# A change to a kernel

A Trainium2 kernel in Tile for eight cores. Each change is traced through the code before it is run; then its result is given, and at the end why.

## The inputs

From the reference program:

~~~python
kernel_name = 'mk_decoder_postln_d1_seqx_r8_b83754'
~~~

The reference program's inputs, by name, type and shape, before any split over the cores:

~~~text
x: bfloat16 [16, 128, 256]
ctx_512: bfloat16 [16, 128, 64]
L0_attn_conv_w: bfloat16 [8192, 1, 4]
L0_attn_w_qkv: bfloat16 [256, 8192]
L0_attn_w_z: bfloat16 [256, 4096]
L0_attn_w_b: bfloat16 [256, 32]
L0_attn_w_a: bfloat16 [256, 32]
L0_attn_w_out: bfloat16 [4096, 256]
L0_attn_dt_bias: bfloat16 [32]
L0_attn_A_log: bfloat16 [32]
L0_attn_norm_w: bfloat16 [128]
L0_ffn_Wr: bfloat16 [256, 7]
L0_ffn_br: bfloat16 [7]
L0_ffn_gate_bias: bfloat16 [7]
L0_ffn_Wup: bfloat16 [7, 256, 256]
L0_ffn_bup: bfloat16 [7, 256]
L0_ffn_Wgate: bfloat16 [7, 256, 256]
L0_ffn_bgate: bfloat16 [7, 256]
L0_ffn_Wdown: bfloat16 [7, 256, 256]
L0_ffn_bdown: bfloat16 [7, 256]
L0_ffn_Wsu: bfloat16 [256, 256]
L0_ffn_bsu: bfloat16 [256]
L0_ffn_Wsg: bfloat16 [256, 256]
L0_ffn_bsg: bfloat16 [256]
L0_ffn_Wsd: bfloat16 [256, 256]
L0_ffn_bsd: bfloat16 [256]
~~~

## The kernel

This version passes the check below. Parts that the changes do not touch are left out, as marked.

~~~python
import bisect
import math
from contextlib import ExitStack
import ml_dtypes
import numpy as np
import concourse.bass as bass
import concourse.tile as tile
from concourse import mybir
from concourse.kernels.custom_comms.mesh import (
    tile_mesh_allgather_device,
    tile_mesh_alltoall_device,
)
BF = mybir.dt.bfloat16
F32 = mybir.dt.float32
ACT = mybir.ActivationFunctionType
OP = mybir.AluOpType
AX = mybir.AxisListType
ALL8 = ("core_a", "core_b", "hbm")
GROUPS = [list(range(8))]
NB = 4
NH = 4
NU = NB * NH
def input_shard_spec():
    return {
        "ctx_512": (ALL8, None, None),
        "L0_attn_w_z": (None, ALL8),
        "L0_attn_w_b": (None, ALL8),
        "L0_attn_w_a": (None, ALL8),
        "L0_attn_w_out": (ALL8, None),
        "L0_attn_dt_bias": (ALL8,),
        "L0_attn_A_log": (ALL8,),
    }
def _const_table():
    cols = {}
    parts = []
    pos = 0
    def add(name, arr):
        nonlocal pos
        a = np.zeros((128, arr.shape[1]), np.float32)
        a[: arr.shape[0]] = arr
        cols[name] = (pos, arr.shape[1])
        parts.append(a)
        pos += arr.shape[1]
    i = np.arange(128)
    add("ident", np.eye(128))
    add("mneg", np.where(i[None, :] < i[:, None], -1e9, 0.0))
    r, c = i[:, None] % 32, np.arange(32)[None, :]
    add("irep", (r == c).astype(np.float32))
    for name, lo, hi in (("m8", 1, 8), ("mo", 8, 32)):
        m = (i[:, None] // hi == i[None, :] // hi) & (i[:, None] // lo != i[None, :] // lo)
        add(name, m.astype(np.float32))
    add("bd", (i[:, None] // 32 == i[None, :] // 32).astype(np.float32))
    add("p02", np.diag((i // 32 % 2 == 0).astype(np.float32)))
    add("p13", np.diag((i // 32 % 2 == 1).astype(np.float32)))
    z = np.zeros((128, 128))
    for g in range(4):
        for u in range(16):
            z[u // 4, 32 * g + u] = 1
    add("sel", z)
    z = np.zeros((128, 16, 128))
    for s in range(3):
        for u in range(16):
            z[32 * s + u, u] = 1
    ind = z.reshape(128, -1)
    add("nident", -np.eye(128))
    rep = np.zeros((64, 2, 128))
    for h in range(32):
        for d in range(8):
            rep[(h // 4) * 8 + d, h // 16, (h % 16) * 8 + d] = 1
    add("rep", rep.reshape(64, -1))
    add("hmask", (i[:, None] // 8 == np.arange(16)[None, :]).astype(np.float32))
    add("ones", np.ones((128, 1)))
    return np.concatenate(parts, 1).astype(ml_dtypes.bfloat16), ind.astype(ml_dtypes.bfloat16), cols
class Op:
    __slots__ = ("idx", "eng", "cost", "fn", "deps", "succ", "alloc", "free", "rel", "lat", "sets", "prio", "done", "start", "e")
class Lazy:
    def __init__(self, make, tag, bufs):
        self.make, self.tag, self.bufs, self.real = make, tag, bufs, None
    @property
    def t(self):
        if self.real is None:
            self.real = self.make()
        return self.real
class Plan:
    HOP = 120.0
    TABLE = 1283.0
    def __init__(self):
        self.ops = []
        self.writers = {}
        self.readers = {}
        self.users = {}
        self.first = {}
    def op(self, eng, fn, R=(), W=(), rel=0.0, lat=0.0, sets=None):
        o = Op()
        o.idx, o.cost, o.fn, o.rel, o.lat, o.sets = len(self.ops), dict(eng), fn, rel, lat, sets
        o.deps, o.succ, o.alloc, o.free, o.done, o.start, o.e = set(), [], [], [], None, None, None
        for k in R:
            if k in self.writers:
                o.deps.add(self.writers[k])
            self.readers.setdefault(k, set()).add(o.idx)
        for k in W:
            if k in self.writers:
                o.deps.add(self.writers[k])
            o.deps |= self.readers.get(k, set())
            self.writers[k] = o.idx
            self.readers[k] = set()
        o.deps.discard(o.idx)
        for k in list(R) + list(W):
            lz = k[0] if isinstance(k, tuple) else k
            if isinstance(lz, Lazy):
                if lz not in self.first:
                    self.first[lz] = o.idx
                    o.alloc.append(lz)
                self.users[lz] = self.users.get(lz, set()) | {o.idx}
        self.ops.append(o)
    def schedule(self):
        ops = self.ops
        n = len(ops)
        for o in ops:
            for d in o.deps:
                ops[d].succ.append(o.idx)
        soft = [[] for _ in range(n)]
        bytag = {}
        for lz in sorted(self.first, key=self.first.get):
            seq = bytag.setdefault(lz.tag, [])
            seq.append(lz)
            if lz.tag != "ps" and len(seq) > lz.bufs:
                for u in self.users[seq[-1 - lz.bufs]]:
                    if u < self.first[lz]:
                        soft[u].append(self.first[lz])
        turn = bytag
        for o in reversed(ops):
            c = min(o.cost.values()) + o.lat
            o.prio = c + max([ops[k].prio + self.HOP for k in o.succ + soft[o.idx]], default=0.0)
        left = {lz: len(u) for lz, u in self.users.items()}
        live = {}
        slots = {}
        need = [len(o.deps) for o in ops]
        at = [o.rel for o in ops]
        free = {e: 0.0 for e in "PADGS"}
        table = None
        ready = {o.idx for o in ops if not need[o.idx]}
        order = []
        while ready:
            best = None
            for k in ready:
                o = ops[k]
                t = at[k]
                ok = True
                for lz in o.alloc:
                    have = slots.setdefault(lz.tag, [0.0] * lz.bufs)
                    if not have or (lz.tag != "ps" and turn[lz.tag][0] is not lz):
                        ok = False
                        break
                    t = max(t, min(have))
                if not ok:
                    continue
                for e, c in o.cost.items():
                    st = max(t, free[e])
                    pen = 0.0
                    if e == "A" and o.sets and table not in o.sets:
                        pen = self.TABLE
                    key = (st + pen, -o.prio) if pen else (st, -o.prio)
                    cand = (key[0], key[1], k, e, st, c + pen)
                    if best is None or cand < best:
                        best = cand
            assert best is not None, f"no operation can be placed: {[(ops[k].idx, [z.tag for z in ops[k].alloc]) for k in ready][:40]}"
            t0 = best[0]
            _, _, k, e, st, c = best
            o = ops[k]
            for other in ready:
                if other == k:
                    continue
                q = ops[other]
                if q.prio <= o.prio or e not in q.cost:
                    continue
                t = at[other]
                ok = True
                for lz in q.alloc:
                    have = slots.setdefault(lz.tag, [0.0] * lz.bufs)
                    ok = ok and bool(have) and (lz.tag == "ps" or turn[lz.tag][0] is lz)
                    if have:
                        t = max(t, min(have))
                if not ok:
                    continue
                s2 = max(t, free[e])
                if e == "A" and q.sets and table not in q.sets:
                    continue
                if s2 <= st + 0.5 * c and min(q.cost, key=q.cost.get) == e:
                    k, o, st, c = other, q, s2, q.cost[e]
            ready.discard(k)
            if e == "A" and o.sets and table not in o.sets:
                table = min(o.sets)
            for lz in o.alloc:
                have = slots[lz.tag]
                have.remove(min(have))
                turn[lz.tag].remove(lz)
            end = st + c
            free[e] = end
            o.start, o.done, o.e = st, end, e
            order.append(o)
            for lz in {q[0] if isinstance(q, tuple) else q for q in self.touch(o)}:
                left[lz] -= 1
                live[lz] = max(live.get(lz, 0.0), end + o.lat)
                if left[lz] == 0:
                    slots[lz.tag].append(live[lz] + self.HOP)
            for m in o.succ:
                need[m] -= 1
                at[m] = max(at[m], end + o.lat + self.HOP)
                if need[m] == 0:
                    ready.add(m)
        assert len(order) == n, "operations left over"
        order.sort(key=lambda o: (o.start, o.idx))
        return order
    def touch(self, o):
        if not hasattr(self, "_touch"):
            self._touch = {}
            for lz, us in self.users.items():
                for u in us:
                    self._touch.setdefault(u, []).append(lz)
        return self._touch.get(o.idx, [])
    def run(self):
        for o in self.schedule():
            o.fn(o.e)
def kernel(tc, ins, outs):
    nc = tc.nc
    out = outs[0]
    with ExitStack() as es:
        cst = es.enter_context(tc.tile_pool(name="cst", bufs=1))
        wk = es.enter_context(tc.tile_pool(name="wk", bufs=1))
        ps = es.enter_context(tc.tile_pool(name="ps", bufs=1, space=bass.MemoryType.PSUM))
        uid = [0]
        def lazy(shape, dtype, tag, bufs=1, pool=None):
            uid[0] += 1
            name = f"{tag}_{uid[0]}"
            return Lazy(lambda: (pool or wk).tile(list(shape), dtype, tag=tag, bufs=bufs, name=name), tag, bufs)
        def psum(shape=(128, 512), dtype=F32):
            return lazy(shape, dtype, "ps", 8, ps)
        def one(shape, dtype, name):
            return cst.tile(list(shape), dtype, name=name)
        def mm(o, l, r, start, stop):
            nc.tensor.matmul(o, l, r, start=start, stop=stop, skip_group_check=True)
        def act(o, i, f=ACT.Copy, **kw):
            nc.scalar.activation(o, i, f, **kw)
        def tt(o, a, b, op=OP.mult, e="D"):
            (nc.gpsimd if e == "G" else nc.vector).tensor_tensor(o, a, b, op=op)
        def copy(e, o, i):
            if e == "A":
                nc.scalar.activation(o, i, ACT.Copy)
            else:
                (nc.gpsimd if e == "G" else nc.vector).tensor_copy(o, i)
        plan = Plan()
        op = plan.op
        EXP, SILU, LN, TANH = (0,), (18,), (5,), (0, 18)
# ... lines 255 to 258 left out
        C = one([128, table.shape[1]], BF, "consts")
        x = ins["x"]
        def gb(g):
            return (8 * (g % 2)) + (g // 2)
        xbt = lazy([128, 32, 128], BF, "pt")
        xb = xbt.t[:].rearrange("p (g b c) t -> p g b (c t)", g=4, b=4)
        def load_x(g):
            b0 = gb(g)
            nc.sync.dma_start(out=xb[:, g], in_=x[b0 : b0 + 7 : 2].rearrange("b t h -> t b h"))
# ... lines 268 to 274 left out
        def load_w(m, o, base, n):
            nc.sync.dma_start(out=wq[:, :, o : o + n], in_=wqkv[:, :, bass.ds(pid * n + base, n)])
            src = cvw[bass.ds(pid * n + base, n), :, :].rearrange("(m p) o s -> p m (o s)", p=128)
            nc.sync.dma_start(out=cwb[:, m : m + n // 128, :], in_=src)
        ctx = one([128, 2, 64], BF, "ctx")
        nc.scalar.dma_start(out=ctx[:], in_=ins["ctx_512"].rearrange("b t c -> t b c"))
# ... lines 281 to 286 left out
        for k, nm in enumerate(("L0_attn_dt_bias", "L0_attn_A_log")):
            nc.scalar.dma_start(out=rowc[0:4, k : k + 1], in_=ins[nm][:].unsqueeze(1))
        load_x(1)
        load_w(2, 256, 2048, 256)
# ... lines 291 to 293 left out
        RH = one([128, NU, 128], BF, "RH")
# ... lines 295 to 300 left out
        nw = one([128, 1], BF, "nw")
        nc.sync.dma_start(out=nw[:], in_=ins["L0_attn_norm_w"][:].unsqueeze(1))
        xown = one([128, 2, 256], BF, "xown")
        nc.sync.dma_start(out=xown[:], in_=x[bass.ds(pid * 2, 2)].rearrange("b t h -> t b h"))
# ... lines 305 to 317 left out
        for k, (nm, sh) in enumerate((("bgate", "bsg"), ("bdown", "bsd"), ("bup", "bsu"))):
            nc.gpsimd.dma_start(out=bgd[0:7, k], in_=ins["L0_ffn_" + nm][:, :])
            nc.gpsimd.dma_start(out=bgd[7:8, k], in_=ins["L0_ffn_" + sh][:].unsqueeze(0))
        wrb = one([128, 2, 7], BF, "wrb")
        nc.gpsimd.dma_start(out=wrb[:], in_=ins["L0_ffn_Wr"].rearrange("(k p) c -> p k c", p=128))
        brb = one([128, 2, 8], BF, "brb")
        nc.vector.memset(brb[:], 0.0)
        for k, nm in enumerate(("L0_ffn_br", "L0_ffn_gate_bias")):
            nc.gpsimd.dma_start(out=brb[:, k, 0:7], in_=ins[nm][:].unsqueeze(0).broadcast_to([128, 7]))
        def cc(name):
            o, n = col[name]
            return C[:, o : o + n]
        ident = cc("ident")
        irep = cc("irep")
        def bc(ap, n):
            return ap.unsqueeze(1).broadcast_to([ap.shape[0], n, ap.shape[1]])
        nident = cc("nident")
        def pick(u, k=128, src=None):
            return (ident if src is None else src)[0:k, u : u + 1].broadcast_to([k, 128])
        half = one([128, 8], F32, "half")
# ... lines 338 to 342 left out
        U = []
# ... lines 344 to 347 left out
        PL = []
# ... lines 349 to 354 left out
        nc.vector.memset(va[:], 1.0)
        def stage(pcost, pfn, ecost, efn, R=(), Re=(), dst=(), shape=(128, 512), dtype=F32, rel=0.0, sets=None):
            p = psum(shape, dtype)
            lz = [k for k in dst if isinstance(k[0] if isinstance(k, tuple) else k, Lazy)]
            op({"P": pcost}, lambda e: pfn(p.t), R=R, W=[p] + lz, rel=rel)
            op(ecost, lambda e: efn(e, p.t), R=[p] + list(Re), W=list(dst), sets=sets)
            return p
        xT = one([128, 2, 4, 512], BF, "xT")
        XREL = (11000.0, 15000.0, 16300.0, 17900.0)
        def transpose_x(g):
            for k in range(2):
                def pe(p, k=k):
                    for b in range(4):
                        nc.tensor.transpose(p[:, b], xb[:, g, b, 128 * k : 128 * k + 128], ident)
                stage(
                    430, pe, {"D": 331, "A": 478},
                    lambda e, p, k=k: copy(e, xT[:, k, g], p[:].rearrange("p b t -> p (b t)")),
                    R=[xbt], dst=[("xT", g)] if k else [("xT0", g)], shape=(128, 4, 128), dtype=BF, rel=XREL[g],
                )
        def X(g):
            return [("xT0", g), ("xT", g)]
        rowf = one([128, 2], F32, "rowf")
        cwf = one([128, 8, 4], F32, "cwf")
        dg = one([128, 8, 4, 128], BF, "dg")
        def diag(m, rel):
            def f(e):
                for s in range(4):
                    nc.vector.tensor_scalar(dg[:, m, s], ident, cwf[:, m, s : s + 1], None, op0=OP.mult)
            op({"D": 652}, f, R=[("cwf", m // 2 * 2 if m < 4 else 4)], W=[("dg", m)], rel=rel)
        def taps(m, n, rel):
            op({"D": 85}, lambda e: nc.vector.tensor_copy(cwf[:, m : m + n], cwb[:, m : m + n]), W=[("cwf", m)], rel=rel)
        XS = [one([128, 8, 128], BF, f"XS{k}") for k in range(2)]
        MS = [(one([128, 8, 128], BF, f"M64{k}"), one([128, 8, 128], BF, f"M128{k}")) for k in range(3)]
        def zeros():
            for k in range(3):
                for n in range(2):
                    op({"G": 881, "D": 300}, lambda e, k=k, n=n: (nc.gpsimd if e == "G" else nc.vector).memset(MS[k][n][:], 0.0), W=[("MS", k)], rel=17000.0)
            for k in range(2):
                op({"G": 881, "D": 300}, lambda e, k=k: (nc.gpsimd if e == "G" else nc.vector).memset(XS[k][0:64], 0.0), W=[("XS", k)], rel=17000.0)
# ... lines 394 to 396 left out
        def rows():
            def ex(e, p):
                act(rowf[:, 1:2], p[:, 1:2], ACT.Exp)
                act(rowf[:, 0:1], p[:, 0:1])
            stage(30, lambda p: mm(p[:], cc("sel"), rowc[:], True, True), {"A": 300}, ex, dst=["rowf"], shape=(128, 2), rel=13500.0, sets=EXP)
        def gates():
# ... lines 403 to 406 left out
            def WA():
                return WAl.t[:].rearrange("p a b c -> p (a b c)")[:, 0:3584].rearrange("p (w k b c) -> p w k b c", w=2, k=2, b=4)
            op({"G": 3015, "D": 1000}, lambda e: (nc.gpsimd if e == "G" else nc.vector).memset(WAl.t[:], 0.0), W=[WAl])
            def fill(e):
                for b in range(4):
                    nc.gpsimd.tensor_copy(WA()[:, :, :, b, 96 + b : 96 + b + 13 : 4], wab[:])
            op({"G": 560}, fill, W=[WAl], rel=13500.0)
            for w in range(2):
                def pe(p, w=w):
                    n = 0
                    for g in range(4):
                        for b in range(4):
                            for k in range(2):
                                r = xT[:, k, g, 128 * b : 128 * b + 128]
                                mm(p[:], WA()[:, w, k, b, 96 - 32 * g : 224 - 32 * g], r, n == 0, n == 31)
                                n += 1
                def ev(e, p, w=w):
                    ab = abl.t[:].rearrange("p (w t) -> p w t", w=2)
                    if w == 0:
                        nc.vector.tensor_scalar(ab[:, 0], p[:], rowf[:, 0:1], None, op0=OP.add)
                    else:
                        nc.vector.tensor_scalar(ab[:, 1], p[:], -1.0, None, op0=OP.mult)
# ... lines 429 to 433 left out
            def chain(e):
                nc.vector.scalar_tensor_tensor(spf, abl.t[:], 0.0, spf, op0=OP.max, op1=OP.subtract)
                gg, G = gl.t[:, 0:128], gl.t[:, 128:256]
                nc.vector.tensor_scalar(gg, sp[:, 0], rowf[:, 1:2], -1.0, op0=OP.mult, op1=OP.mult)
                nc.vector.tensor_tensor_scan(G, onesf[:], gg, 0.0, op0=OP.mult, op1=OP.add)
                nc.vector.scalar_tensor_tensor(ll.t[:, 0:128], sp[:, 1], -1.0, G, op0=OP.mult, op1=OP.subtract)
            op({"D": 1500}, chain, R=[(abl, 0), (abl, 1), "rowf"], W=["sp", gl, ll])
            def split3(dst, src, tmp):
                nc.vector.tensor_copy(dst[0][:], src)
                tt(tmp, src, dst[0][:], OP.subtract)
                nc.vector.tensor_copy(dst[1][:], tmp)
                tt(dst[2][:], tmp, dst[1][:], OP.subtract)
# ... lines 446 to 448 left out
                def put(e, g=g):
                    for s in range(3):
                        nc.vector.tensor_copy(PL[g][32 * s : 32 * s + 16], Ps[s][32 * g : 32 * g + 16])
# ... lines 452 to 454 left out
        def load_rows(g):
            def f(e):
                for k in range(3):
                    nc.sync.dma_start(out=RH[96 + k : 97 + k], in_=Gs[k][32 * g : 32 * g + 16])
            op({"S": 1600}, f, R=["Gs"], W=["RH"], lat=1900.0, rel=19000.0)
        wof = one([128, 4, 256], BF, "wof")
        nwf = one([128, 1], F32, "nwf")
        def out_weights():
            def f(e):
                nc.vector.tensor_copy(nwf[:], nw[:])
                nc.vector.tensor_scalar(wof[:], wo, nwf[:, 0:1], None, op0=OP.mult)
            op({"D": 600}, f, R=[wot], W=["wof"], rel=23000.0)
        st = [dict() for _ in range(4)]
        ucnt = [0]
        WREL = {4: 13200.0, 2: 15300.0, 0: 16700.0}
        def upsample(g, m):
# ... lines 471 to 473 left out
            def pe(p):
                for k in range(2):
                    mm(p[:], wq[:, k, 128 * m : 128 * m + 128], xT[:, k, g], k == 0, k == 1)
            stage(
                526, pe, {"A": 478, "D": 598},
                lambda e, p: copy(e, u[:, :, 4:132], p[:].rearrange("p (b t) -> p b t", b=4)),
                R=X(g) + [("U", i)], dst=[("U", i)], rel=WREL[4 if m >= 4 else m // 2 * 2],
            )
            return u, ("U", i)
        def conv_v(g):
            v = lazy([128, 4, 512], BF, "v", 3)
            st[g]["v"] = v
            for h in range(4):
                u, uk = upsample(g, 4 + h)
                def pe(p, u=u, h=h):
                    for b in range(4):
                        for s in range(4):
                            mm(p[:, b], u[:, b, 1 + s : 129 + s], dg[:, 4 + h, s], s == 0, s == 3)
                stage(
                    1060, pe, {"A": 478},
                    lambda e, p, h=h: act(v.t[:, :, 128 * h : 128 * h + 128], p[:], ACT.Silu),
                    R=[uk, ("dg", 4 + h)], dst=[(v, h)], shape=(128, 4, 128), sets=SILU,
                )
        def conv_qk(g):
            S = st[g]
# ... lines 499 to 501 left out
            for pair in ((2, 3), (0, 1)):
                for m in pair:
                    u, uk = upsample(g, m)
                    def pe(p, u=u, m=m):
                        for s in range(4):
                            mm(p[:], dg[:, m, s], u[:, :, 1 + s : 129 + s], s == 0, s == 3)
                    stage(1052, pe, {"A": 478}, lambda e, p, m=m: act(qk.t[:, m], p[:], ACT.Silu), R=[uk, ("dg", m)], dst=[(qk, m)], sets=SILU)
                    sq = sqs[m] = lazy([128, 512], BF, "sq", 2)
                    op({"D": 335}, lambda e, m=m, sq=sq: tt(sq.t[:], qk.t[:, m], qk.t[:, m]), R=[(qk, m)], W=[sq])
                def sums(p, pair=pair):
                    for j, m in enumerate(pair):
                        for b in range(4):
                            mm(p[:, j, b : b + 1], sqs[m].t[:, 128 * b : 128 * b + 128], cc("ones"), True, True)
                if pair[0] == 2:
                    ss, cp, cn = (one([128, 2, 4], F32, f"{n}{g}") for n in ("ss", "cp", "cn"))
                    def ev(e, p):
                        nc.vector.tensor_scalar(ss[:], p[:], 1e-6, None, op0=OP.add)
                        nc.vector.reciprocal(cp[:], ss[:])
                        nc.vector.tensor_scalar(cn[:], cp[:], -1.0, None, op0=OP.mult)
                    stage(100, sums, {"D": 500}, ev, R=[sqs[2], sqs[3]], dst=[("cp", g)], shape=(128, 2, 4))
                    rt = one([128, 8], F32, f"rt{g}")
                    op({"G": 1619}, lambda e: tt(rt[:], ss[:].rearrange("p k b -> p (k b)"), half[:], OP.pow, e="G"), R=[("cp", g)], W=[("rt", g)])
                    S["cp"], S["cn"], S["rt"] = cp, cn, rt
                else:
                    qe = one([128, 2, 4], F32, f"qe{g}")
                    S["qe"] = qe
                    stage(
                        100, sums, {"D": 75},
                        lambda e, p: nc.vector.tensor_scalar(qe[:], p[:], 1.28e-4, 1.28e-10, op0=OP.mult, op1=OP.add),
                        R=[sqs[0], sqs[1]], dst=[("qe", g)], shape=(128, 2, 4),
                    )
        def decay(g):
            S = st[g]
            S["D"] = []
            for h in range(4):
                D = lazy([128, 4, 128], BF, "D", 4)
                def pe(p, h=h):
                    mm(p[:], PL[g][:], RH[:, 4 * h : 4 * h + 4], True, False)
                    mm(p[:], ident, bc(cc("mneg"), 4), False, True)
                stage(526, pe, {"A": 478}, lambda e, p, D=D: act(D.t[:], p[:], ACT.Exp), R=["RH", ("PL", g)], dst=[D], shape=(128, 4, 128), sets=EXP)
                S["D"].append(D)
            if g < 3:
                load_rows(g + 1)
        def scores(g):
            S = st[g]
            qk = S["qk"]
            S["M"], S["AT"] = [], []
            def cbc(t, kh):
                return t[:, kh].unsqueeze(2).broadcast_to([128, 4, 128])
            for kh in range(2):
                kk = lazy([128, 4, 128], BF, "kk", 2)
                def pe(p, kh=kh):
                    for b in range(4):
                        kb = qk.t[:, 2 + kh, 128 * b : 128 * b + 128]
                        mm(p[:, b], kb, kb, True, True)
                stage(264, pe, {"D": 602}, lambda e, p, kh=kh, kk=kk: tt(kk.t[:], p[:], cbc(S["cn"], kh)), R=[(qk, 2 + kh)], Re=[("cp", g)], dst=[kk], shape=(128, 4, 128))
                m8 = lazy([128, 8, 128], BF, "m8", 3)
                mo = lazy([128, 8, 128], BF, "mo", 3)
                mi = (2 * g + kh) % 3
                for nm, dst in (("m8", m8), ("mo", mo)):
                    kx = lazy([128, 4, 128], BF, "k" + nm, 2)
                    op({"D": 335}, lambda e, kk=kk, kx=kx, nm=nm: tt(kx.t[:], kk.t[:], bc(cc(nm), 4)), R=[kk], W=[kx])
                    for j in range(2):
                        D = S["D"][2 * kh + j]
                        op({"D": 335}, lambda e, j=j, D=D, dst=dst, kx=kx: tt(dst.t[:, 4 * j : 4 * j + 4], D.t[:], kx.t[:]), R=[D, kx], W=[(dst, j)])
                for j in range(2):
                    D = S["D"][2 * kh + j]
                    js = slice(4 * j, 4 * j + 4)
                    def f64(e, j=j, D=D, kk=kk, js=js, mi=mi):
                        for a in (0, 64):
                            c = slice(a + 32, a + 64)
                            tt(MS[mi][0][a : a + 32, js, c], D.t[a : a + 32, :, c], kk.t[a : a + 32, :, c], e="G")
                    def f128(e, j=j, D=D, kk=kk, js=js, mi=mi):
                        tt(MS[mi][1][0:64, js, 64:128], D.t[0:64, :, 64:128], kk.t[0:64, :, 64:128], e="G")
                    op({"G": 780}, f64, R=[D, kk], W=[("M64", mi, j)])
                    op({"G": 640}, f128, R=[D, kk], W=[("M128", mi, j)])
                S["M"].append((m8, mo, mi))
            for kh in range(2):
                kq = lazy([128, 4, 128], BF, "kq", 1)
                def pe(p, kh=kh):
                    for b in range(4):
                        c = slice(128 * b, 128 * b + 128)
                        mm(p[:, b], qk.t[:, 2 + kh, c], qk.t[:, kh, c], True, True)
                stage(264, pe, {"D": 602}, lambda e, p, kh=kh, kq=kq: tt(kq.t[:], p[:], cbc(S["cp"], kh)), R=[(qk, 2 + kh), (qk, kh)], Re=[("cp", g)], dst=[kq], shape=(128, 4, 128))
                AT = lazy([128, 8, 128], BF, "AT", 4)
                for j in range(2):
                    D = S["D"][2 * kh + j]
                    op({"D": 335}, lambda e, j=j, D=D, AT=AT, kq=kq: tt(AT.t[:, 4 * j : 4 * j + 4], D.t[:], kq.t[:]), R=[D, kq], W=[(AT, j)])
                S["AT"].append(AT)
        def invert(g, kh):
            m8, mo, mi = st[g]["M"][kh]
            M64, M128 = MS[mi]
            K8, KO = [(m8, 0), (m8, 1)], [(mo, 0), (mo, 1)]
            K64 = [("MS", mi), ("M64", mi, 0), ("M64", mi, 1)]
            K128 = [("MS", mi), ("M128", mi, 0), ("M128", mi, 1)]
            def mult(lhs, rhs_of, dst, R, w=32, plus=False, shp=None):
                def pe(p):
                    if plus:
                        mm(p[:], ident, bc(irep, 8), True, False)
                    for u in range(8):
                        mm(p[:, u], lhs()[:, u], rhs_of(u), not plus, True)
                c = 131 if w == 32 else 264
                stage(
                    c + (131 if plus else 0), pe, {"A": 264, "D": 330} if w == 32 else {"A": 478, "D": 598},
                    lambda e, p: copy(e, dst.t[:], p[:]), R=R, dst=[dst], shape=(128, 8, w),
                )
            def expand(src, tag):
                xe = lazy([128, 8, 4, 32], BF, f"xe{kh}", 1)
                def f(e):
                    tt(
                        xe.t[:],
                        src.t[:].unsqueeze(2).broadcast_to([128, 8, 4, 32]),
                        cc("bd").rearrange("p (a c) -> p a c", a=4).unsqueeze(1).broadcast_to([128, 8, 4, 32]),
                    )
                op({"D": 602}, f, R=[src], W=[xe])
                dst = lazy([128, 8, 128], BF, f"{tag}{kh}", 1)
                def pe(p):
                    for u in range(8):
                        nc.tensor.transpose(p[:, u], xe.t[:, u].rearrange("p a c -> p (a c)"), ident)
                stage(528, pe, {"D": 598, "A": 904}, lambda e, p: copy(e, dst.t[:], p[:]), R=[xe], dst=[dst], shape=(128, 8, 128), dtype=BF)
                return dst
            Xc = None
            for it in range(7):
                Xn = lazy([128, 8, 32], BF, f"Xc{kh}", 2)
                mult(lambda: m8.t, (lambda u: irep) if Xc is None else (lambda u, Xc=Xc: Xc.t[:, u]), Xn, K8 + ([Xc] if Xc else []), plus=True)
                Xc = Xn
                yield
            X8T = expand(Xc, "X8T")
            yield
            Y = Xc
            for it in range(3):
                Z = lazy([128, 8, 32], BF, f"Zc{kh}", 1)
                mult(lambda: mo.t, lambda u, Y=Y: Y.t[:, u], Z, KO + [Y], plus=True)
                yield
                Yn = lazy([128, 8, 32], BF, f"Xc{kh}", 2)
                mult(lambda: X8T.t, lambda u, Z=Z: Z.t[:, u], Yn, [X8T, Z])
                Y = Yn
                yield
            A1 = expand(Y, "A1")
            t1 = lazy([128, 8, 32], BF, f"t1{kh}", 1)
            mult(lambda: M64, lambda u: Y.t[:, u], t1, K64 + [Y])
            yield
            X64 = lazy([128, 2, 8, 32], BF, f"X64{kh}", 1)
            def pe(p):
                mm(p[:, 1], cc("p13"), Y.t[:], True, True)
                mm(p[:, 0], cc("p02"), Y.t[:], True, False)
                for u in range(8):
                    mm(p[:, 0, u], A1.t[:, u], t1.t[:, u], False, True)
            stage(393, pe, {"A": 478, "D": 598}, lambda e, p: copy(e, X64.t[:], p[:]), R=[Y, A1, t1], dst=[X64], shape=(128, 2, 8, 32))
            yield
            Xf = XS[kh]
            for r in range(2):
                def place(e, r=r):
                    rr = slice(64 * r, 64 * r + 64)
                    o = Xf[rr, :, 64 * r : 64 * r + 64].rearrange("p u (a c) -> p a u c", a=2)
                    copy(e, o, X64.t[rr])
                op({"G": 550, "D": 330}, place, R=[X64, ("XS", kh)], W=[("XSp", kh, r)])
            th = lazy([128, 8, 64], BF, f"th{kh}", 1)
            mult(lambda: M128, lambda u: X64.t[:, :, u], th, K128 + [X64], 64)
            yield
            Sx = lazy([128, 8, 64], BF, f"Sx{kh}", 1)
            mult(lambda: A1.t, lambda u: th.t[:, u], Sx, [A1, th], 64)
            yield
            Vx = lazy([128, 8, 64], BF, f"Vx{kh}", 1)
            mult(lambda: M64, lambda u: Sx.t[:, u], Vx, K64 + [Sx], 64)
            yield
            def pe2(p):
                mm(p[:], ident, Sx.t[:], True, False)
                for u in range(8):
                    mm(p[:, u], A1.t[:, u], Vx.t[:, u], False, True)
            stage(530, pe2, {"A": 478, "D": 598}, lambda e, p: copy(e, Xf[64:128, :, 0:64], p[64:128]), R=[Sx, A1, Vx, ("XS", kh)], dst=[("XSp", kh, 2)], shape=(128, 8, 64))
            yield
        def outs_(g, ys):
            S = st[g]
            v, rt = S["v"], S["rt"]
            og = lazy([128, 4, 512], BF, "og", 1)
            zs, BTs, osqs, ris = {}, {}, {}, {}
            def zh(h):
                z = zs[h] = lazy([128, 512], BF, "z", 2)
                def pe(p):
                    for k in range(2):
                        mm(p[:], wz[:, k, 128 * h : 128 * h + 128], xT[:, k, g], k == 0, k == 1)
                stage(526, pe, {"A": 478}, lambda e, p: act(z.t[:], p[:], ACT.Silu), R=X(g), dst=[z], sets=SILU)
            def bt(h):
                kh = h // 2
                BT = BTs[h] = lazy([128, 4, 128], BF, "BT", 2)
                def pe(p):
                    for b in range(4):
                        ub = 4 * (h % 2) + b
                        mm(p[:, b], XS[kh][:, ub], S["AT"][kh].t[:, ub], True, True)
                def ev(e, p):
                    tt(BT.t[:], p[:], rt[:, 4 * kh : 4 * kh + 4].unsqueeze(2).broadcast_to([128, 4, 128]))
                stage(264, pe, {"D": 602}, ev, R=[("XS", kh)] + [("XSp", kh, r) for r in range(3)] + [(S["AT"][kh], h % 2)], Re=[("rt", g)], dst=[BT], shape=(128, 4, 128))
            def oh(h):
                def pe(p):
                    for b in range(4):
                        mm(p[:, b], v.t[:, b, 128 * h : 128 * h + 128], BTs[h].t[:, b], True, True)
                stage(264, pe, {"D": 602}, lambda e, p: tt(og.t[:, h], p[:].rearrange("p b t -> p (b t)"), zs[h].t[:]), R=[(v, h), BTs[h], zs[h]], dst=[(og, h)], shape=(128, 4, 128))
                osq = osqs[h] = lazy([128, 512], BF, "osq", 2)
                def sqr(e):
                    if e == "A":
                        act(osq.t[:], og.t[:, h], ACT.Square)
                    else:
                        tt(osq.t[:], og.t[:, h], og.t[:, h], e=e)
                op({"G": 1107, "A": 520, "D": 335}, sqr, R=[(og, h)], W=[osq])
            def sums(kh):
                vv = lazy([128, 2, 4], F32, "vv", 2)
                ri = ris[kh] = lazy([128, 8], BF, "ri", 2)
                def pe(p):
                    for j in range(2):
                        for b in range(4):
                            mm(p[:, j, b : b + 1], osqs[2 * kh + j].t[:, 128 * b : 128 * b + 128], cc("ones"), True, True)
                def ev(e, p):
                    nc.vector.scalar_tensor_tensor(vv.t[:], p[:], 1.0 / 128, bc(S["qe"][:, kh], 2), op0=OP.mult, op1=OP.add)
                stage(100, pe, {"D": 77}, ev, R=[osqs[2 * kh], osqs[2 * kh + 1]], Re=[("qe", g)], dst=[vv], shape=(128, 2, 4))
                op({"G": 1619}, lambda e: tt(ri.t[:], vv.t[:].rearrange("p a b -> p (a b)"), mhalf[:], OP.pow, e="G"), R=[vv], W=[ri])
            def onh(h):
                def pe(p):
                    for b in range(4):
                        j = 4 * (h % 2) + b
                        mm(p[:, b], ris[h // 2].t[:, j : j + 1].broadcast_to([128, 128]), ident, True, True)
                stage(264, pe, {"D": 602}, lambda e, p: tt(og.t[:, h], p[:].rearrange("p b t -> p (b t)"), og.t[:, h]), R=[ris[h // 2]], Re=[(og, h)], dst=[(og, h)], shape=(128, 4, 128))
            def yb(b2):
                def pe(p):
                    for j in range(2):
                        b = 2 * b2 + j
                        for h in range(4):
                            mm(p[:, j], og.t[:, h, 128 * b : 128 * b + 128], wof[:, h], h == 0, h == 3)
                d0 = 4 * (g % 2) + 2 * b2
                stage(1050, pe, {"A": 478, "D": 598}, lambda e, p: copy(e, ys.t[:, d0 : d0 + 2], p[:]), R=[(og, h) for h in range(4)] + ["wof"], dst=[(ys, d0)], shape=(128, 2, 256))
            for f, h in (
                (zh, 0), (zh, 1), (bt, 0), (bt, 1), (oh, 0), (oh, 1), (sums, 0), (zh, 2), (zh, 3), (bt, 2), (bt, 3),
# ... lines 734 to 738 left out
        def ctx_prep(hb):
            KB = KBs[hb] = lazy([128, 2, 16, 128], BF, "KB", 2)
            op({"G": 180}, lambda e: nc.gpsimd.tensor_copy(va[:, hb, :, 0:8], ctx[:, hb].rearrange("p (k d) -> p k d", d=8)), W=[("va", hb)], rel=14000.0)
            ct = one([64, 128], BF, f"ct{hb}")
            cr = lazy([128, 2, 128], BF, "cr", 1)
            stage(110, lambda p: nc.tensor.transpose(p[:], ctx[:, hb], ident), {"D": 135, "A": 200}, lambda e, p: copy(e, ct[:], p[:]), dst=[("ct", hb)], shape=(64, 128), dtype=BF, rel=14000.0)
            def pe(p):
                rep = cc("rep").rearrange("p (c m) -> p c m", c=2)
                for c in range(2):
                    mm(p[:, c], rep[0:64, c], ct[:], True, True)
            stage(300, pe, {"D": 335, "A": 265}, lambda e, p: copy(e, cr.t[:], p[:]), R=[("ct", hb)], dst=[cr], shape=(128, 2, 128))
            for c in range(2):
                for q in range(0, 16, 4):
                    def f(e, c=c, q=q):
                        hm = cc("hmask").unsqueeze(2).broadcast_to([128, 16, 128])
                        tt(KB.t[:, c, q : q + 4], bc(cr.t[:, c], 4), hm[:, q : q + 4], e=e)
                    op({"G": 1000, "D": 602}, f, R=[cr], W=[(KB, c)])
        def layernorm(dst_ap, src_ap, R, W, psrc=None, c1=331):
            bs, mv, rs = (one([128, n], F32, f"ln{n}_{len(plan.ops)}") for n in (6, 2, 1))
            key = ("ln", len(plan.ops))
            def f1(e):
                nc.vector.bn_stats(bs[:], src_ap())
                nc.vector.bn_aggr(mv[:], bs[:])
                nc.vector.tensor_scalar(rs[:], mv[:, 1:2], 1e-5, None, op0=OP.add)
            op({"D": 331 + 75 + 69 + 250}, f1, R=R, W=[key])
            op({"G": 505}, lambda e: tt(rs[:], rs[:], mhalf[:, 0:1], OP.pow, e="G"), W=[key])
            op({"D": 400}, lambda e: nc.vector.tensor_scalar(dst_ap(), src_ap(), mv[:, 0:1], rs[:, 0:1], op0=OP.subtract, op1=OP.mult), R=list(R) + [key], W=W)
        identf = one([128, 128], F32, "identf")
        wrf = one([128, 2, 7], F32, "wrf")
        brf = one([128, 2, 8], F32, "brf")
        def ffn_prep():
            def f(e):
                nc.gpsimd.tensor_copy(identf[:], ident)
                nc.gpsimd.tensor_copy(wrf[:], wrb[:])
                nc.gpsimd.tensor_copy(brf[:], brb[:])
                nc.gpsimd.memset(brf[:, 1, 7:8], -1e30)
            op({"G": 700}, f, W=["ffn"], rel=24000.0)
        def tail(hb, recv, rl):
            KB = KBs[hb]
# ... lines 778 to 781 left out
            def pe0(e):
                p = p0.t
                mm(p[:], ident, xown[:, hb], True, False)
                for r in range(8):
                    mm(p[:], ident, recv()[:, r], False, r == 7)
            op({"P": 1900}, pe0, R=[("rv", hb), rl], W=[p0])
            layernorm(lambda: x1.t[:], lambda: p0.t[:], [p0], [x1])
            yield
            op({"D": 202, "A": 300}, lambda e: copy(e, x1b.t[:], x1.t[:]), R=[x1], W=[x1b])
            def pex(p):
                for c in range(2):
                    nc.tensor.transpose(p[:, c], x1b.t[:, 128 * c : 128 * c + 128], ident)
            stage(220, pex, {"D": 198, "A": 265}, lambda e, p: copy(e, xt.t[:], p[:]), R=[x1b], dst=[xt], shape=(128, 2, 128), dtype=BF)
            yield
            pt = lazy([128, 32, 128], BF, "pt")
            mts = []
            for c in range(2):
                for q in range(4):
                    def pe(p, c=c, q=q):
                        mm(p[:], xt.t[:, c], KB.t[:, c, 4 * q : 4 * q + 4], True, True)
                    stage(
                        300, pe, {"D": 598},
                        lambda e, p, c=c, q=q: nc.vector.tensor_reduce(mxp[:, c, 4 * q : 4 * q + 4], p[:], axis=AX.X, op=OP.max),
                        R=[xt, (KB, c)], dst=[("mxp", c, q)], shape=(128, 4, 128),
                    )
                    yield
                mt = lazy([128, 128], BF, f"mt{c}")
                mts.append(mt)
                stage(
                    110, lambda p, c=c: nc.tensor.transpose(p[:], mxp[:, c], ident), {"D": 131, "A": 160},
                    lambda e, p, mt=mt: copy(e, mt.t[:], p[:]), R=[("mxp", c, q) for q in range(4)], dst=[mt], shape=(128, 128), dtype=BF,
                )
            for c in range(2):
                for q in range(4):
                    def pe(p, c=c, q=q):
                        for j in range(4):
                            h = 4 * q + j
                            mm(p[:, j], KB.t[:, c, h], xt.t[:, c], True, False)
                            mm(p[:, j], pick(h, 128, nident), mts[c].t[:], False, True)
                    def ev(e, p, c=c, q=q):
                        o = 16 * c + 4 * q
                        act(pt.t[:, o : o + 4], p[:], ACT.Exp, scale=1.0 / math.sqrt(8.0))
# ... lines 824 to 828 left out
            def pv(p):
                for h in range(32):
                    mm(p[:, h], pt.t[:, h], va[:, hb, h // 4], True, True)
            def ev(e, p):
                xf = xo.t[:].rearrange("p (h d) -> p h d", d=8)
                nc.vector.reciprocal(rc[:], p[:, :, 8])
                tt(xf, p[:, :, 0:8], rc[:].unsqueeze(2).broadcast_to([128, 32, 8]))
                tt(xo.t[:], xo.t[:], x1.t[:], OP.add)
# ... lines 837 to 842 left out
            def pet(e):
                for c in range(2):
                    nc.tensor.transpose(pq.t[:, c], x2.t[:, 128 * c : 128 * c + 128], identf[:])
            op({"P": 430}, pet, R=[x2, "ffn"], W=[pq])
            op({"A": 265}, lambda e: act(x2b.t[:], pq.t[:]), R=[pq], W=[x2b])
            op({"D": 331}, lambda e: nc.vector.tensor_copy(x2t.t[:].rearrange("p (c t) -> p c t", c=2), pq.t[:]), R=[pq], W=[x2t])
# ... lines 849 to 852 left out
            def perr(p):
                for c in range(2):
                    mm(p[:, 0:7], x2t.t[:, 128 * c : 128 * c + 128], wrf[:, c], c == 0, c == 1)
            def ev1(e, p):
                nc.vector.memset(lg[:], 0.0)
                tt(lg[:, 0:7], p[:, 0:7], brf[:, 0, 0:7], OP.add)
                tt(bg[:], lg[:], brf[:, 1], OP.add)
                nc.vector.max(m8[:], bg[:])
                nc.vector.tensor_scalar(mk[:], bg[:], m8[:, 1:2], None, op0=OP.is_ge)
                nc.vector.tensor_scalar(pen[:], mk[:], 1.0, 1e30, op0=OP.subtract, op1=OP.mult)
                tt(pen[:], pen[:], lg[:], OP.add)
                nc.vector.tensor_reduce(nmx[:], pen[:], axis=AX.X, op=OP.max, negate=True)
            stage(40, perr, {"D": 1600}, ev1, R=[x2t, "ffn"], dst=[("r1", hb)], shape=(128, 8))
            op({"A": 193}, lambda e: act(ex[:], pen[:], ACT.Exp, bias=nmx[:, 0:1]), R=[("r1", hb)], W=[("r2", hb)], sets=EXP)
            def ev2(e):
                nc.vector.tensor_reduce(sm[:], ex[:], axis=AX.X, op=OP.add)
                nc.vector.reciprocal(rsm[:], sm[:])
                nc.vector.tensor_scalar(pr[:, 0:7], ex[:, 0:7], rsm[:, 0:1], None, op0=OP.mult)
# ... lines 871 to 873 left out
                def up(p, e2=e2):
                    for j in range(2):
                        e = 2 * e2 + j
                        for i in range(2):
                            for k in range(2):
                                mm(p[:, j, i], Wf["up"][:, e, k, 128 * i : 128 * i + 128], x2b.t[:, k], k == 0, False)
                            mm(p[:, j, i], bgd[:, 2, 128 * i : 128 * i + 128], pick(e), False, True)
# ... lines 881 to 883 left out
            stage(110, lambda p: nc.tensor.transpose(p[:], pr[:], ident), {"D": 131, "A": 160}, lambda e, p: copy(e, prT.t[:], p[:]), R=["prp"], dst=[prT], shape=(128, 128), dtype=BF)
            for e4 in range(2):
                pb = lazy([128, 4, 128], BF, "pb", 2)
                def peb(p, e4=e4):
                    for j in range(4):
                        mm(p[:, j], pick(4 * e4 + j), prT.t[:], True, True)
                stage(264, peb, {"A": 478, "D": 598}, lambda e, p, pb=pb: copy(e, pb.t[:], p[:]), R=[prT], dst=[pb], shape=(128, 4, 128))
                def mul(e, e4=e4, pb=pb):
                    o = slice(4 * e4, 4 * e4 + 4)
                    for i in range(2):
                        tt(ugp.t[:, 1, o, i], ugp.t[:, 0, o, i], pb.t[:], e=e)
# ... lines 895 to 898 left out
                def peg(p, e2=e2):
                    for j in range(2):
                        e = 2 * e2 + j
                        for i in range(2):
                            for k in range(2):
                                mm(p[:, j, i], Wf["gate"][:, e, k, 128 * i : 128 * i + 128], ugp.t[:, 0, e, k], k == 0, False)
                            mm(p[:, j, i], bgd[:, 0, 128 * i : 128 * i + 128], pick(e), False, True)
# ... lines 906 to 910 left out
            def ped(p):
                mm(p[:], prT.t[:], bgd[:, 1], True, False)
                for e in range(8):
                    for k in range(2):
                        mm(p[:], ugp.t[:, 1, e, k], Wf["down"][:, e, k], False, e == 7 and k == 1)
# ... lines 916 to 919 left out
            def gather(e):
                every = el.t[:, 0:16].rearrange("p (r x) t -> p r (x t)", r=8)
                tile_mesh_allgather_device(tc, every, of[:], "R p f -> S p R f", replica_groups=GROUPS)
                nc.sync.dma_start(out=out[hb::2].rearrange("r p f -> p r f"), in_=every)
            op({"G": 100}, gather, R=[("of", hb)], W=[el], lat=6000.0)
            yield
        def drain(*gens):
            for ge in gens:
                for _ in ge or ():
                    pass
        def send(i, ys):
            rl = lazy([128, 32, 128], BF, "pt")
            def recv():
                return rl.t[:, 0:16].rearrange("p (r x) t -> p r (x t)", r=8)
            op({"G": 100}, lambda e: tile_mesh_alltoall_device(tc, recv(), ys.t[:], replica_groups=GROUPS), R=[(ys, d) for d in (0, 2, 4, 6)], W=[("rv", i), rl], lat=4500.0)
            return recv, rl
# ... lines 936 to 973 left out
        ENG = mybir.EngineType
# ... lines 975 to 977 left out
~~~

## The check

Each version is built for the chip and then run in the instruction-level simulator with its race detector on. The run must end, and the outputs must be finite and agree with the reference within bounds. A version can fail by a data race, a semaphore race, a deadlock, NaN or inf, wrong values, a read of memory that it has not written, or a refusal by the build. The simulator fills memory that was never written with NaN and refuses most reads of bytes that still belong to an earlier tile. Tile gives a tile its slot at its first write; tiles of one tag take their slots in the order in which the code first writes them, while other ready work may be reordered; a deadlock over slots is found when the kernel is built.

## Change 1, to the kernel above

~~~diff
--- before.py
+++ after.py
@@ -72,7 +72,7 @@
     add("ones", np.ones((128, 1)))
     return np.concatenate(parts, 1).astype(ml_dtypes.bfloat16), ind.astype(ml_dtypes.bfloat16), cols
 class Op:
-    __slots__ = ("idx", "eng", "cost", "fn", "deps", "succ", "alloc", "free", "rel", "lat", "sets", "prio", "done", "start", "e")
+    __slots__ = ("idx", "eng", "cost", "fn", "deps", "succ", "rel", "lat", "sets", "prio", "done", "start", "e")
 class Lazy:
     def __init__(self, make, tag, bufs):
         self.make, self.tag, self.bufs, self.real = make, tag, bufs, None
@@ -90,10 +90,11 @@
         self.readers = {}
         self.users = {}
         self.first = {}
+        self.given = set()
     def op(self, eng, fn, R=(), W=(), rel=0.0, lat=0.0, sets=None):
         o = Op()
         o.idx, o.cost, o.fn, o.rel, o.lat, o.sets = len(self.ops), dict(eng), fn, rel, lat, sets
-        o.deps, o.succ, o.alloc, o.free, o.done, o.start, o.e = set(), [], [], [], None, None, None
+        o.deps, o.succ, o.done, o.start, o.e = set(), [], None, None, None
         for k in R:
             if k in self.writers:
                 o.deps.add(self.writers[k])
@@ -110,7 +111,6 @@
             if isinstance(lz, Lazy):
                 if lz not in self.first:
                     self.first[lz] = o.idx
-                    o.alloc.append(lz)
                 self.users[lz] = self.users.get(lz, set()) | {o.idx}
         self.ops.append(o)
     def schedule(self):
@@ -147,7 +147,7 @@
                 o = ops[k]
                 t = at[k]
                 ok = True
-                for lz in o.alloc:
+                for lz in self.fresh(o):
                     have = slots.setdefault(lz.tag, [0.0] * lz.bufs)
                     if not have or (lz.tag != "ps" and turn[lz.tag][0] is not lz):
                         ok = False
@@ -164,7 +164,7 @@
                     cand = (key[0], key[1], k, e, st, c + pen)
                     if best is None or cand < best:
                         best = cand
-            assert best is not None, f"no operation can be placed: {[(ops[k].idx, [z.tag for z in ops[k].alloc]) for k in ready][:40]}"
+            assert best is not None, f"no operation can be placed: {[(ops[k].idx, [z.tag for z in self.fresh(ops[k])]) for k in ready][:40]}"
             t0 = best[0]
             _, _, k, e, st, c = best
             o = ops[k]
@@ -176,7 +176,7 @@
                     continue
                 t = at[other]
                 ok = True
-                for lz in q.alloc:
+                for lz in self.fresh(q):
                     have = slots.setdefault(lz.tag, [0.0] * lz.bufs)
                     ok = ok and bool(have) and (lz.tag == "ps" or turn[lz.tag][0] is lz)
                     if have:
@@ -191,15 +191,16 @@
             ready.discard(k)
             if e == "A" and o.sets and table not in o.sets:
                 table = min(o.sets)
-            for lz in o.alloc:
+            for lz in self.fresh(o):
                 have = slots[lz.tag]
                 have.remove(min(have))
                 turn[lz.tag].remove(lz)
+                self.given.add(lz)
             end = st + c
             free[e] = end
             o.start, o.done, o.e = st, end, e
             order.append(o)
-            for lz in {q[0] if isinstance(q, tuple) else q for q in self.touch(o)}:
+            for lz in self.touch(o):
                 left[lz] -= 1
                 live[lz] = max(live.get(lz, 0.0), end + o.lat)
                 if left[lz] == 0:
@@ -212,6 +213,8 @@
         assert len(order) == n, "operations left over"
         order.sort(key=lambda o: (o.start, o.idx))
         return order
+    def fresh(self, o):
+        return [lz for lz in self.touch(o) if lz not in self.given]
     def touch(self, o):
         if not hasattr(self, "_touch"):
             self._touch = {}
@@ -596,29 +599,28 @@
             K128 = [("MS", mi), ("M128", mi, 0), ("M128", mi, 1)]
             def mult(lhs, rhs_of, dst, R, w=32, plus=False, shp=None):
                 def pe(p):
+                    for u in range(8):
+                        mm(p[:, u], lhs()[:, u], rhs_of(u), True, True)
+                def ev(e, p):
                     if plus:
-                        mm(p[:], ident, bc(irep, 8), True, False)
-                    for u in range(8):
-                        mm(p[:, u], lhs()[:, u], rhs_of(u), not plus, True)
+                        tt(dst.t[:], p[:], bc(irep, 8), OP.add)
+                    else:
+                        copy(e, dst.t[:], p[:])
                 c = 131 if w == 32 else 264
-                stage(
-                    c + (131 if plus else 0), pe, {"A": 264, "D": 330} if w == 32 else {"A": 478, "D": 598},
-                    lambda e, p: copy(e, dst.t[:], p[:]), R=R, dst=[dst], shape=(128, 8, w),
-                )
+                ec = {"D": 335} if plus else {"A": 264, "D": 330} if w == 32 else {"A": 478, "D": 598}
+                stage(c, pe, ec, ev, R=R, dst=[dst], shape=(128, 8, w))
             def expand(src, tag):
-                xe = lazy([128, 8, 4, 32], BF, f"xe{kh}", 1)
+                xe = lazy([128, 8, 32], BF, f"xe{kh}", 1)
+                op({"D": 330}, lambda e: nc.vector.transpose(xe.t[:].rearrange("p u c -> p (u c)"), src.t[:].rearrange("p u c -> p (u c)")), R=[src], W=[xe])
+                dst = lazy([128, 8, 128], BF, f"{tag}{kh}", 1)
                 def f(e):
                     tt(
-                        xe.t[:],
-                        src.t[:].unsqueeze(2).broadcast_to([128, 8, 4, 32]),
+                        dst.t[:].rearrange("p u (a c) -> p u a c", a=4),
+                        xe.t[:].unsqueeze(2).broadcast_to([128, 8, 4, 32]),
                         cc("bd").rearrange("p (a c) -> p a c", a=4).unsqueeze(1).broadcast_to([128, 8, 4, 32]),
+                        e=e,
                     )
-                op({"D": 602}, f, R=[src], W=[xe])
-                dst = lazy([128, 8, 128], BF, f"{tag}{kh}", 1)
-                def pe(p):
-                    for u in range(8):
-                        nc.tensor.transpose(p[:, u], xe.t[:, u].rearrange("p a c -> p (a c)"), ident)
-                stage(528, pe, {"D": 598, "A": 904}, lambda e, p: copy(e, dst.t[:], p[:]), R=[xe], dst=[dst], shape=(128, 8, 128), dtype=BF)
+                op({"D": 602, "G": 2000}, f, R=[xe], W=[dst])
                 return dst
             Xc = None
             for it in range(7):
@@ -681,7 +683,7 @@
                 def pe(p):
                     for k in range(2):
                         mm(p[:], wz[:, k, 128 * h : 128 * h + 128], xT[:, k, g], k == 0, k == 1)
-                stage(526, pe, {"A": 478}, lambda e, p: act(z.t[:], p[:], ACT.Silu), R=X(g), dst=[z], sets=SILU)
+                stage(526, pe, {"A": 478}, lambda e, p: act(z.t[:], p[:], ACT.Silu), R=X(g), dst=[z], sets=SILU, rel=20500.0)
             def bt(h):
                 kh = h // 2
                 BT = BTs[h] = lazy([128, 4, 128], BF, "BT", 2)
~~~

### Trace

1. The hunks, in order.
 - `Op.__slots__`: drops `alloc` and `free`; `op()` no longer fills them.
 - `Plan.__init__`: adds `self.given`.
 - `schedule()`: the placeability loop, the assert text, the swap loop and the commit loop now use `self.fresh(o)`. The commit adds to `given`. The release loop iterates `self.touch(o)` directly.
 - New `fresh`: the Lazies an op touches that are not yet given.
 - `mult`: the `ident` x `irep` matmul goes, each `u` matmul becomes start/stop True, and the add moves to VectorE with PSUM `p` and SBUF `irep`.
 - `expand`: `xe` shrinks to [128, 8, 32] and is filled by `nc.vector.transpose`. `dst` is written by a masked multiply on D or G. The PE transposes and their PSUM tile go.
 - `zh`: `rel=20500.0`.

2. Removed names. Printed uses of `o.alloc` are the init, the append, the two loops, the assert and the commit, and all are replaced. `free` as a slot is only initialised; the local `free` dict in `schedule` is separate. No printed reader of either attribute remains.

3. Is `touch` complete when `fresh` first calls it? `_touch` is built lazily from `self.users`. The first call is inside `schedule`, after `run` has been reached and every `op` recorded. `users[lz]` is a set of indices, so each Lazy occurs once per op. The old set comprehension over `touch(o)` gave the same Lazies, so `left[lz] -= 1` still counts once per user.

4. What changes in placement? Take `v`, with writers keyed `(v, 0)` to `(v, 3)`. Formerly only the first recorded op carried it in `alloc`, and an op on `(v, 1)` could be placed first with no slot check. Now whichever is placed first must find `turn["v"][0] is v` and a free slot, and takes it. Later ops see `v` in `given` and check nothing. On commit, `slots[lz.tag]` exists, since the check that admitted the op ran `setdefault`. This holds on the swap path too, because `q` passed its own loop.

5. Can the stricter rule leave nothing placeable, so that the assert fires? Take the lowest-index unplaced op. Its deps are lower, hence placed. A fresh Lazy of it must be at the front of its tag: any Lazy ahead has a smaller `first`, that op is placed, and so it was given. Slots of a tag go out in turn order, so holders are earlier Lazies, and those whose users all have lower indices have been released. Progress thus needs only that recorded order fits the buffer counts, which the former rule needed as well. An op with two fresh Lazies of one non-`ps` tag would fail, but no printed op has this: `f` in `expand` touches `xe{kh}` and `X8T{kh}` or `A1{kh}`, which differ.

6. Could the 8 `ps` slots, exempt from turn, be trapped? A PE op in `stage` lists its Lazy `dst`, so the evacuation takes no new slot; it waits only on `Re` keys. `rt` comes from a G op without PSUM. `cp` comes from a `sums` stage, and the stages waiting on it are bounded by `kk` (2 bufs) and `kq` (1), so at most three banks wait. The change also removes the PSUM use of `expand`. Nothing here fills eight.

7. Ops that first touch a Lazy by reading: `transpose_x` has `R=[xbt]`, and `xbt` belongs to `pt`. It was recorded before the other `pt` Lazies, so it heads the turn list; its tile already exists through `xbt.t`. Whichever `transpose_x` is placed first takes the slot, and `rl` and `pt` wait for its release.

8. Does emission still respect real slots? A released slot is stamped `live + HOP`, a taker starts at or after it, and the final sort is by `start`. The last user of the old tile is therefore emitted before the first write of the new one.

9. `mult` with `plus`. At `it = 0`, `rhs_of(u)` is `irep` and `p` is (128, 8, 32) fp32, 1024 bytes in one bank. Eight matmuls write columns 32u to 32u+31, each a closed group. Does a later start disturb an earlier one? The Trainium skill on PSUM says that a first matmul clears written-bits over the bank and not data; no group adds afterwards, so all eight results stand. Every column of `p` is written before the read.

10. The add: `tt(dst.t[:], p[:], bc(irep, 8), OP.add)`. `bc` gives [128, 8, 32] from [128, 32], matching `p` and `dst`. There is one PSUM input and one SBUF input on VectorE, and the cost is `{"D": 335}`, so it is never sent to G. The old sum was fp32 in PSUM and then rounded to bf16; the new one adds in fp32 and rounds once. `plus` occurs only with w = 32: seven Neumann steps and three `Z` steps. Without `plus`, the code is the old copy. `dst`, `plus` and `rhs_of` are arguments of each `mult` call, so the closures bind correctly.

11. `expand`, the transpose. `src` and `xe` are both viewed [128, 256] bf16 in SBUF, both dims multiples of 32. The Trainium skill on VectorE says that its transpose handles 32x32 blocks independently. So xe[32a+i, u, c] = src[32a+c, u, i]. With a = 1, u = 3, i = 2, c = 5: xe[34, 3, 5] = src[37, 3, 2].

12. The mask: dst[32a'+i, u, a, c] = xe[32a'+i, u, c] * bd[32a'+i, 32a+c]. `bd` is 1 only for a = a'. The old code built a block diagonal with src[p, u, c] and transposed the whole 128x128; its entry at row 32a+i, column 32a+c is src[32a+c, u, i]. For the sample, dst[34, 3, 37] is src[37, 3, 2] both ways. First (u = 0, a = 0) and last (u = 7, a = 3) blocks follow the same formula. Off-block zeros come from finite `xe` times 0.

13. Coverage and engine rules. `dst` is written whole, 8*4*32 = 1024 elements per partition, and `xe` whole, 256. Both inputs of the multiply are SBUF starting at partition 0, so G is legal and has no PSUM operand. Each partition reads only itself, so no core needs another's data. The G op follows the VectorE transpose through `xe`, a tracked tile.

14. Plan keys: the transpose has R=[src], W=[xe]; the multiply R=[xe], W=[dst]; consumers list `X8T` or `A1`. `Xc` has two slots: X8T's `src` is also the first `Y`, and each `Yn` takes the other slot after its predecessor's last reader, as recorded. The final `Y` is read by its `expand`, `t1` and X64. Nothing cycles.

15. `zh` with `rel=20500.0`: it only raises `at`. X(g) and `wz` remain needed, and `z` has two slots. Lines of `outs_`, `gates`, `tail`, `upsample` and `conv_qk` are partly left out, but the diff does not touch them there.

16. SBUF: `xe` falls from 2048 to 512 bytes per partition per kh; no tag grows.

17. Weighing: the riskiest new access is the blockwise transpose feeding `dst`; the formula with `bd` in step 12 closes it. The placement rule closes by the lowest-index argument of step 5. No fault stands, so a pass is forecast, with residual doubt about reordered slots in unprinted lines.

Verdict before the run: it passes the check (chance of passing: 86 in 100).

### Result

The version deadlocked.

~~~text
concourse.bass_interp.DeadlockException: Deadlock detected!
Tile z_228_1483 (needed by I-1484, InstActivation from kernel.py::247) is waiting for a slot of tag 'z' of pool 'wk' (bufs=2); all of that tag's slots are held by z_213_742, z_226_1476.
Tile ps_264_1561 (needed by I-1562, InstMatmult from kernel.py::245) is waiting for a slot of tag 'ps' of pool 'ps' (bufs=8); all of that tag's slots are held by ps_205_1494, ps_221_1435, ps_229_1471, ps_231_1478, ps_233_1485, ps_343_1501, ps_347_1533, ps_350_1552.
If the tiles on a line above must be live at the same time, raise bufs= for their tag or give some of them another tag.
Core 0, ins I-1532, InstActivation from kernel.py::247 deadlocked waiting for instruction I-1484, InstActivation from kernel.py::247 to start in instruction I-1532
Core 0, ins I-1551, InstActivation from kernel.py::252 deadlocked waiting for instruction I-1532, InstActivation from kernel.py::247 to start in instruction I-1551
Core 0, ins I-1563, InstMatmult from kernel.py::245 deadlocked waiting for instruction I-1562, InstMatmult from kernel.py::245 to start in instruction I-1563
Core 0, ins I-1564, InstMatmult from kernel.py::245 deadlocked waiting for instruction I-1563, InstMatmult from kernel.py::245 to start in instruction I-1564
Core 0, ins I-1566, InstMatmult from kernel.py::245 deadlocked waiting for instruction I-1565, InstMatmult from /opt
~~~

## Trying a fix

The message has I-1484 waiting for a `z` slot, with z_213 and z_226 holding both, and I-1562 waiting for a full `ps`. By the counter in `outs_`, z_226 and z_228 are heads 2 and 3, z_213 is head 1, and ps_221 is the bank of `oh(1)`. That bank's evacuation is the last reader of z_213. But `stage` gives `R` only to its PE operation, and `oh` lists `zs[h]` only there, so the plan frees the slot when the matmuls end. `ec = {"D": 335}` and the transpose load VectorE, likely delaying the evacuation until after I-1484 and behind VectorE work that needs I-1532 or I-1551, both queued behind I-1484. The message is cut before VectorE. The evacuation must count as a user, through `Re`. No other printed stage evacuation omits a Lazy it reads; the attention evacuation reads `x1`, but its stage call is left out.

~~~diff
--- before.py
+++ after.py
@@ -699,5 +699,5 @@
                     for b in range(4):
                         mm(p[:, b], v.t[:, b, 128 * h : 128 * h + 128], BTs[h].t[:, b], True, True)
-                stage(264, pe, {"D": 602}, lambda e, p: tt(og.t[:, h], p[:].rearrange("p b t -> p (b t)"), zs[h].t[:]), R=[(v, h), BTs[h], zs[h]], dst=[(og, h)], shape=(128, 4, 128))
+                stage(264, pe, {"D": 602}, lambda e, p: tt(og.t[:, h], p[:].rearrange("p b t -> p (b t)"), zs[h].t[:]), R=[(v, h), BTs[h], zs[h]], Re=[zs[h]], dst=[(og, h)], shape=(128, 4, 128))
                 osq = osqs[h] = lazy([128, 512], BF, "osq", 2)
                 def sqr(e):
~~~

With `Re=[zs[h]]` the plan releases a `z` slot only after the multiply that reads it, so the head 3 activation is emitted behind the evacuation of `oh(1)`. In recorded order heads 0 and 1 finish before head 2 takes a slot, so two buffers suffice and no space is added. The new emission order may expose a similar omission in a left-out stage; that is the main doubt. Chance of passing: 83 in 100.

The patched version passed the check.

The pass confirms that a slot for `z` must outlast the multiply that reads it; the patched version was not run on a chip. It does not show which VectorE operation stood in the way, which remains an inference. The patch cures the fault. It gives up the early placement of a later `zh` matmul ahead of that multiply, and keeps all of the change. The left-out attention stage that reads `x1.t` deserves the same check.

## Why change 1 failed

The rule that decides the case is that a planner may hand on a slot only after every real accessor of the tile. It comes from the message, in which a slot stays held until its tile is released, and from the code's own counting in `left[lz]`. The same lines stand in the starting kernel, where only the timing of the schedule protected them. The change moved work to D and added `rel=20500.0`, which altered that timing.

On a chip. The build stops while the instructions are being ordered, so no program exists and nothing reaches a chip.

The trace in hindsight. Step 8 failed: "The last user of the old tile is therefore emitted before the first write of the new one." It took `users` for the set of real accessors. Step 5 asks only whether the planner's assert can fire, and there it held: every op was placed and no assert fired. Step 17 went too far in letting step 5 close the placement rule, because that argument says nothing about the real slots.

Step 15 came to the right tag and stopped: "X(g) and `wz` remain needed, and `z` has two slots." It looked at who writes `z` and not at who reads it. No step visited `oh`, because the diff does not touch it. A comparison of each closure's reads with its op's lists would have shown the gap. The exact order of placement needs a run, but the missing user is printed.

Step 6 ends "Nothing here fills eight." It argued this only in the planner's model; the message shows all eight real banks held. Its "it waits only on `Re` keys" is also too narrow: an evacuation whose `dst` is not a Lazy, such as `("XSp", kh, 2)`, also waits for the earlier readers of that key.

To carry over. When a change shifts costs or release times in a planner that recycles slots from declared users, check that every tile a closure reads is declared on that op, or on an op that must come after it, in untouched stages too. An undeclared last reader may be safe only through the old timing.
